# A change to a kernel

A Trainium2 kernel in Tile for eight cores. Each change is traced through the code before it is run; then its result is given, and at the end why.

## The inputs

From the reference program:

~~~python
kernel_name = 'mk_adj_preln_d2_adj_r2_7ee320'
~~~

The reference program's inputs, by name, type and shape, before any split over the cores:

~~~text
x: bfloat16 [8192, 128]
adj: bfloat16 [8192, 8192]
L0_gnn_W: bfloat16 [128, 128]
L0_gnn_b: bfloat16 [128]
L1_gnn_gcn_w: bfloat16 [128, 128]
L1_gnn_gcn_b: bfloat16 [128]
L1_gnn_ln_g: bfloat16 [128]
L1_gnn_ln_b: bfloat16 [128]
L1_gnn_w_in: bfloat16 [128, 512]
L1_gnn_conv_w: bfloat16 [256, 4]
L1_gnn_conv_b: bfloat16 [256]
L1_gnn_w_xp: bfloat16 [256, 40]
L1_gnn_w_dt: bfloat16 [8, 256]
L1_gnn_b_dt: bfloat16 [256]
L1_gnn_A_log: bfloat16 [256, 16]
L1_gnn_D_skip: bfloat16 [256]
L1_gnn_w_out: bfloat16 [256, 128]
~~~

## The kernel

This version passes the check below. Lines that stand in the diff are not repeated here, as marked.

~~~python
from collections import deque
import numpy as np
import concourse.bass as bass
import concourse.tile as tile
from concourse import mybir
from concourse.masks import make_identity
BF = mybir.dt.bfloat16
F32 = mybir.dt.float32
AF = mybir.ActivationFunctionType
ALU = mybir.AluOpType
PSUM = bass.MemoryType.PSUM
def input_shard_spec():
    return {}
def kernel(tc, ins, outs):
    nc = tc.nc
    V, S, G, T = nc.vector, nc.scalar, nc.gpsimd, nc.tensor
    x, adj, out = ins["x"], ins["adj"], outs[0]
    W0, b0 = ins["L0_gnn_W"], ins["L0_gnn_b"]
    gcn_w, gcn_b = ins["L1_gnn_gcn_w"], ins["L1_gnn_gcn_b"]
    ln_g, ln_b = ins["L1_gnn_ln_g"], ins["L1_gnn_ln_b"]
    w_in, conv_w, conv_b = ins["L1_gnn_w_in"], ins["L1_gnn_conv_w"], ins["L1_gnn_conv_b"]
    w_xp, w_dt, b_dt = ins["L1_gnn_w_xp"], ins["L1_gnn_w_dt"], ins["L1_gnn_b_dt"]
# ... lines 23 to 29 stand in the diff
    rv = [nc.dram_tensor(f"rv{b}", [4, 16, 8, 128], BF, kind="Internal") for b in range(8)]
    bcr = [nc.dram_tensor(f"bcr{b}", [32, 8, 128], BF, kind="Internal") for b in range(8)]
    oall = [nc.dram_tensor(f"oall{b}", [8, 128, 128], BF, kind="Internal") for b in range(8)]
    mask_c = nc.inline_tensor(np.array([[0.0]] + [[1.0]] * 7, np.float32))
    per = tc.alloc_tile_pool(name="per", bufs=1)
    big = tc.alloc_tile_pool(name="big", bufs=1)
    BB = 64 * 128 * 2
    adjT = [big.tile([128, 64, NB[w] * 128], BF, name=f"adjT{w}", offset=waves[w][0] * BB) for w in range(NW)]
    haloT = per.tile([128, 64, 24], BF, name="haloT")
    h2all = per.tile([128, 8, 1024], BF, name="h2all")
    x1 = per.tile([128, 8, 128], F32, name="x1")
    ident = per.tile([128, 128], BF, name="ident")
    identf = per.tile([128, 128], F32, name="identf")
    yr = [per.tile([128, 2, 128], BF, name=f"yr{b}") for b in range(8)]
    drecv = [y[0:8, :, :].rearrange("p h t -> p (h t)").bitcast(F32) for y in yr]
    epsc = per.tile([128, 2], F32, name="epsc")
    WT = per.tile([128, 128], BF, name="WT")
    gw = per.tile([128, 128], BF, name="gw")
    b0bc = per.tile([128, 128], BF, name="b0bc")
    Wk = per.tile([128, 4, 256], BF, name="Wk")
    wz = per.tile([128, 256], BF, name="wz")
    wxp = per.tile([128, 2, 40], BF, name="wxp")
    wbc = per.tile([128, 2, 32], BF, name="wbc")
    wdt = per.tile([8, 256], BF, name="wdt")
    wo = per.tile([128, 2, 128], BF, name="wo")
    vec = per.tile([128, 14], F32, name="vec")
    vb = per.tile([128, 9], BF, name="vb")
    Asc = per.tile([128, 4], F32, name="Asc")
    mask = per.tile([128, 1], F32, name="mask")
    selY = per.tile([128, 32], BF, name="selY")
    Cm = per.tile([128, 128], BF, name="Cm")
    J1 = per.tile([128, 128], BF, name="J1")
    dinv_own = per.tile([128, 8], F32, name="dinv_own")
    dinv = per.tile([128, 8, 8], F32, name="dinv")
    h3h = per.tile([128, 24], BF, name="h3h")
    SO = 7 * BB
    wnat = big.tile([128, 128], BF, name="wnat", offset=SO)
    wxc = big.tile([128, 256], BF, name="wxc", offset=SO + 256)
    cwb = big.tile([128, 1024], BF, name="cwb", offset=SO + 768)
    av = big.tile([128, 4], BF, name="av", offset=SO + 2816)
    ae = big.tile([128, 4], F32, name="ae", offset=SO + 2848)
    gb, gv, bv = vec[:, 0:1], vec[:, 1:2], vec[:, 2:3]
    cb, ncb, zb, nzb, bdt, Dk = vec[:, 3:5], vec[:, 5:7], vec[:, 7:9], vec[:, 9:11], vec[:, 11:13], vb[:, 5:7]
    hp = tc.alloc_tile_pool(name="hp", bufs=1)
    hall = hp.tile([128, 8, 1024], BF, name="hall")
    xo = hp.tile([128, 8, 128], BF, name="xo")
# ... lines 76 to 82 stand in the diff
        V.memset(epsc[:, 0:1], 1e-5)
        V.memset(epsc[:, 1:2], 1e-9)
        V.memset(J1[:], 1.0 / 128)
        def rstd(dst, src, eps):
            S.activation(dst, src, AF.Ln, bias=epsc[:, 0:1] if eps == 1e-5 else epsc[:, 1:2])
            S.activation(dst, dst, AF.Exp, scale=-0.5)
        lp = tc.alloc_tile_pool(name="ln0", bufs=1)
        xv = x[:, :].rearrange("(b c p) m -> c p b m", c=8, p=128)
        nc.sync.dma_start(out=xo[:], in_=xv[bass.ds(pid, 1)].rearrange("c p b m -> (c p) b m"))
        def layer0_norm():
            st = lp.tile([128, 8, 6], F32, name="st")
            mv = lp.tile([128, 8, 2], F32, name="mv")
            nb = lp.tile([128, 8], F32, name="nb")
            for b in range(8):
                V.bn_stats(out=st[:, b, :], in_=xo[:, b, :])
                V.bn_aggr(out=mv[:, b, :], in_=st[:, b, :])
            rstd(mv[:, :, 1], mv[:, :, 1], 1e-5)
            V.scalar_tensor_tensor(nb[:], mv[:, :, 0], -1.0, mv[:, :, 1], op0=ALU.mult, op1=ALU.mult)
            for b in range(8):
                S.activation(h0[:, b, :], xo[:, b, :], AF.Relu, bias=nb[:, b:b + 1], scale=mv[:, b, 1:2])
            inc = cc.remote_dma_broadcast_einops(hall[:], h0[:].rearrange("p b f -> p (b f)"),
# ... lines 104 to 110 stand in the diff
            q.dma_start(out=wxc[:], in_=w_in[:, 0:256])
            q.dma_start(out=wz[:], in_=w_in[:, 256:512])
            q.dma_start(out=gw[:], in_=gcn_w[:, :])
            q.dma_start(out=wxp[:], in_=w_xp[:, :].rearrange("(h p) c -> p h c", h=2))
# ... lines 115 to 121 stand in the diff
            q.dma_start(out=vb[:, 3:5], in_=conv_b[:].rearrange("(h p) -> p h", h=2))
            q.dma_start(out=vb[:, 5:7], in_=D_skip[:].rearrange("(h p) -> p h", h=2))
            q.dma_start(out=vb[:, 7:9], in_=b_dt[:].rearrange("(h p) -> p h", h=2))
# ... lines 125 to 133 stand in the diff
            cwv = cwb[:].rearrange("p (c k) -> p k c", k=4)
            for k in range(4):
                G.tensor_tensor(Wk[:, k, :], wxc[:], cwv[:, k, :], op=ALU.mult)
            for h in range(2):
                for w in range(2):
                    G.tensor_copy(wbc[:, h, :].rearrange("p (g w i) -> p w g i", g=4, w=2)[:, w, :, :],
                                  wxp[:, h, 8 + 16 * w:24 + 16 * w].rearrange("p (g i) -> p g i", g=4))
            G.tensor_tensor(Cm[:], ident[:], J1[:], op=ALU.subtract)
            idv = ident[:].rearrange("p (g d) -> p g d", g=4)
            G.tensor_add(selY[:], idv[:, 0, :], idv[:, 1, :])
            G.tensor_add(selY[:], selY[:], idv[:, 2, :])
            G.tensor_add(selY[:], selY[:], idv[:, 3, :])
            G.tensor_copy(vec[:, 0:3], vb[:, 0:3])
            G.tensor_copy(bdt, vb[:, 7:9])
            S.activation(ae[:], av[:], AF.Exp)
            G.tensor_scalar(Asc[:], ae[:], -1.0, 0.0, op0=ALU.mult, op1=ALU.add)
        def setup_bias(ps):
            lb = vb[:, 2:3]
            for h in range(2):
                for tap in range(4):
                    T.matmul(ps[:, h:h + 1], lhsT=Wk[:, tap, h * 128:(h + 1) * 128], rhs=lb, start=(tap == 0), stop=(tap == 3))
            for h in range(2):
                T.matmul(ps[:, 2 + h:3 + h], lhsT=wz[:, h * 128:(h + 1) * 128], rhs=lb, start=True, stop=True)
            V.tensor_tensor(cb, ps[:, 0:2], vb[:, 3:5], op=ALU.add)
            V.tensor_copy(zb, ps[:, 2:4])
            V.tensor_scalar(ncb, cb, -1.0, 0.0, op0=ALU.mult, op1=ALU.add)
            V.tensor_scalar(nzb, zb, -1.0, 0.0, op0=ALU.mult, op1=ALU.add)
        adv = adj[:, :].rearrange("(b c p) m -> c b p m", c=8, p=128)
        adh = adj[:, :].rearrange("(a q) m -> a q m", q=128)
        acc0 = tc.alloc_tile_pool(name="acc0", bufs=1, space=PSUM)
        a0 = acc0.tile([128, 8, 128], F32, name="a0")
        npool = tc.alloc_tile_pool(name="nat", bufs=5)
        sm = tc.alloc_tile_pool(name="sm", bufs=2)
        tps = tc.alloc_tile_pool(name="tp", bufs=2, space=PSUM)
        dps = tc.alloc_tile_pool(name="dps", bufs=2, space=PSUM)
        def hblk(c, b):
            return hall[:, c, b * 128:(b + 1) * 128]
        def arhs(q, b):
            w, j = wof[b]
            return adjT[w][:, q, j * 128:(j + 1) * 128]
        started = set()
        def mm0(s, ib):
            for c in range(8):
                bank = ib // 4
                first = bank not in started
                started.add(bank)
                T.matmul(a0[:, ib, :], lhsT=hblk(c, s), rhs=arhs(s * 8 + c, ib),
                         start=first, stop=(s == 7 and c == 7), skip_group_check=True)
        pend = deque()
        def drain(n):
            while pend and n > 0:
                mm0(*pend.popleft())
                n -= 1
        dps_t = {}
        dsums = {}
# ... lines 189 to 202 stand in the diff
            acc = dsums[b][:, kc:kc + 1]
            jk = x1[:].rearrange("p b f -> p (b f)").bitcast(BF)
            if kc == 3:
                V.tensor_scalar(jk[:, 0:512], nt[:, 0:512], 1.0, 0.0, op0=ALU.mult, op1=ALU.add, accum_out=dsums[b][:, 3:4])
                d2 = sm.tile([128, 1], F32, name="dp2")
                dsums[b, 2] = d2
# ... lines 209 to 230 stand in the diff
            dsend = sm.tile([1, 128], F32, name="dsend")
            V.tensor_copy(dsend[:], dr[0:1, 0:128])
            inc = cc.remote_dma_broadcast_einops(drecv[b], dsend[:], remote_sem=sems[1 + b],
                                                 repeat="R p c -> S (R p) c")
            cc.wait_inc(sems[1 + b], inc, acquire=[drecv[b]])
        def recv_d(b):
            dr = dps_t[b]
            T.transpose(dr[:, 128:136], drecv[b], identf[0:8, 0:8])
            V.tensor_copy(dinv[:, b, :], dr[:, 128:136])
            for c in range(8):
                V.tensor_scalar(hblk(c, b), hblk(c, b), dinv[:, b, c:c + 1], 0.0, op0=ALU.mult, op1=ALU.add)
            if b == 7:
                return
            for s in range(b + 1):
# ... lines 245 to 311 stand in the diff
                sl = slice(p * 256, p * 256 + 256)
# ... lines 313 to 377 stand in the diff
                for j in range(nb_):
# ... lines 379 to 393 stand in the diff
                                       op0=ALU.add, op1=ALU.mult)
            dbc = ps.tile([128, 2, 256], F32, name="dbc", tag="D")
            for h in range(2):
                T.matmul(dbc[0:8, 0, 0:n], lhsT=wxp[:, h, 0:8], rhs=u[:, h, 0:nb_, :], start=(h == 0), stop=(h == 1))
            for h in range(2):
                T.matmul(dbc[0:32, 1, 0:n], lhsT=wbc[:, h, :], rhs=u[:, h, 0:nb_, :], start=(h == 0), stop=(h == 1))
# ... lines 400 to 521 stand in the diff
    per.release()
~~~

## The check

Each version is built for the chip and then run in the instruction-level simulator with its race detector on. The run must end, and the outputs must be finite and agree with the reference within bounds. A version can fail by a data race, a semaphore race, a deadlock, NaN or inf, wrong values, a read of memory that it has not written, or a refusal by the build. The simulator fills memory that was never written with NaN and refuses most reads of bytes that still belong to an earlier tile. Tile gives a tile its slot at its first write; tiles of one tag take their slots in the order in which the code first writes them, while other ready work may be reordered; a deadlock over slots is found when the kernel is built. The race detector takes semaphore waits and drains, with what follows from them, as order. Queue order serves between TensorE's matmuls and transposes, except in the row-tile case below; on another engine it does not order a compute instruction's write after an earlier compute instruction's read, whatever the distance. It also counts as data races, when nothing orders them, two engines on one PSUM bank and 32-partition quadrant, reads included; two matmuls from different row tiles of one tiling mode into one bank and quadrant; and two Pool instructions in which different Q7 cores both read or both write the same 16 partitions, the cores being counted from each operand's start partition. A wait on an engine's compute instruction covers its earlier compute instructions. Most reads of SBUF or PSUM bytes last written under another tensor's name are refused, padding included.

## Change 1, to the kernel above

~~~diff
--- before.py
+++ after.py
@@ -23,7 +23,7 @@
     A_log, D_skip, w_out = ins["L1_gnn_A_log"], ins["L1_gnn_D_skip"], ins["L1_gnn_w_out"]
     S.preload_act_table_set("natural_log_exp_and_others")
     pid = nc.sync.partition_id()
-    waves = [[0], [1, 2], [3, 4], [5, 6], [7]]
+    waves = [[0], [1], [2, 3], [4, 5], [6, 7]]
     NW = len(waves)
     wof = {b: (w, j) for w, bl in enumerate(waves) for j, b in enumerate(bl)}
     NB = [len(bl) for bl in waves]
@@ -76,7 +76,7 @@
     h0 = hp.tile([128, 8, 128], BF, name="h0")
     shared = [hall[:], h2all[:]] + [y[:] for y in yr]
     shared += [t[:, :, :, :] for t in rv] + [t[:, :, :] for t in bcr] + [t[:, :, :] for t in oall]
-    with tc.collective(replica_groups=[list(range(8))], shared_outs=shared, sems=13 + 4 * 8) as cc:
+    with tc.collective(replica_groups=[list(range(8))], shared_outs=shared, sems=13 + 4 * 8) as cc, tc.manual_schedule():
         sems = list(cc.sems)
         make_identity(nc, ident[:])
         make_identity(nc, identf[:])
@@ -104,7 +104,7 @@
                                                  remote_sem=sems[0], repeat="R p c -> S p R c")
             cc.wait_inc(sems[0], inc, acquire=[hall[:]])
         def load_weights():
-            q = nc.sync
+            q = nc.gpsimd
             q.dma_start(out=wnat[:], in_=W0[:, :])
             q.dma_start(out=b0bc[:], in_=b0[:].unsqueeze(0).to_broadcast([128, 128]))
             q.dma_start(out=cwb[:], in_=conv_w[:, :].rearrange("c k -> (c k)").unsqueeze(0).to_broadcast([128, 1024]))
@@ -115,7 +115,7 @@
             q.dma_start(out=wdt[:], in_=w_dt[:, :])
             q.dma_start(out=wo[:], in_=w_out[:, :].rearrange("(h p) c -> p h c", h=2))
         def load_vecs():
-            q = nc.sync
+            q = nc.gpsimd
             q.dma_start(out=vb[:, 0:1], in_=gcn_b[:].unsqueeze(1))
             q.dma_start(out=vb[:, 1:2], in_=ln_g[:].unsqueeze(1))
             q.dma_start(out=vb[:, 2:3], in_=ln_b[:].unsqueeze(1))
@@ -125,9 +125,9 @@
             Av = A_log[:, :].rearrange("(h s p) (g i) -> s h g p i", h=2, s=8, g=4)
             for g in range(4):
                 for h in range(2):
-                    q.dma_start(out=av[g * 32 + h * 16:g * 32 + h * 16 + 16, :],
+                    nc.sync.dma_start(out=av[g * 32 + h * 16:g * 32 + h * 16 + 16, :],
                                 in_=Av[bass.ds(pid, 1), h, g, :, :].rearrange("s p i -> (s p) i"))
-            q.dma_start(out=mask[:], in_=mask_c[bass.ds(pid, 1), :].to_broadcast([128, 1]))
+            nc.sync.dma_start(out=mask[:], in_=mask_c[bass.ds(pid, 1), :].to_broadcast([128, 1]))
         def setup_compute(ps):
             T.transpose(ps[:, 0:64].bitcast(BF), wnat[:], ident[:])
             V.tensor_copy(WT[:], ps[:, 0:64].bitcast(BF))
@@ -189,14 +189,14 @@
         def load(b, kc):
             nt = npool.tile([128, 2048], BF, name="nt")
             cs = slice(kc * 2048, kc * 2048 + 2048)
-            if b < 8:
-                nc.sync.dma_start(out=nt[:], in_=adv[bass.ds(pid, 1), b, :, cs].rearrange("a p m -> (a p) m"))
-            else:
-                nc.sync.dma_start(out=nt[0:3, :], in_=adh[bass.ds((pid + 63) % 64, 1), 125:128, cs].rearrange("a p m -> (a p) m"))
-                for bb in range(1, 8):
-                    nc.sync.dma_start(out=nt[3 * bb:3 * bb + 3, :],
-                                      in_=adh[bass.ds(pid + 8 * bb - 1, 1), 125:128, cs].rearrange("a p m -> (a p) m"))
+            nc.sync.dma_start(out=nt[:], in_=adv[bass.ds(pid, 1), b, :, cs].rearrange("a p m -> (a p) m"))
             return nt
+        hnat = big.tile([24, 8192], BF, name="hnat", offset=6 * BB)
+        def load_halo():
+            nc.sync.dma_start(out=hnat[0:3, :], in_=adh[bass.ds((pid + 63) % 64, 1), 125:128, :].rearrange("a p m -> (a p) m"))
+            for bb in range(1, 8):
+                nc.sync.dma_start(out=hnat[3 * bb:3 * bb + 3, :],
+                                  in_=adh[bass.ds(pid + 8 * bb - 1, 1), 125:128, :].rearrange("a p m -> (a p) m"))
         def degree(b, kc, nt):
             if kc == 0:
                 dsums[b] = sm.tile([128, 4], F32, name="dp")
@@ -209,22 +209,28 @@
                 S.activation(jk[:, 512:2048], nt[:, 512:2048], AF.Copy, accum_out=d2[:])
             else:
                 S.activation(jk, nt[:], AF.Copy, accum_out=acc)
+        pts = {}
         def transp(b, kc, nt):
+            pt = tps.tile([128, 16, 128], BF, name="pt")
+            pts[b, kc] = pt
             rows = 128 if b < 8 else 24
-            pt = tps.tile([128, 16, 128], BF, name="pt")
             for c in range(16):
-                T.transpose(pt[:, c, 0:rows], nt[0:rows, c * 128:(c + 1) * 128], ident[0:rows, 0:rows])
+                o = c * 128 + (kc * 2048 if b == 8 else 0)
+                T.transpose(pt[:, c, 0:rows], nt[0:rows, o:o + 128], ident[0:rows, 0:rows])
+        def evac(b, kc):
+            pt = pts.pop((b, kc))
             qs = slice(kc * 16, kc * 16 + 16)
             if b < 8:
                 w, j = wof[b]
                 V.tensor_copy(adjT[w][:, qs, j * 128:(j + 1) * 128], pt[:])
             else:
                 V.tensor_copy(haloT[:, qs, :], pt[:, :, 0:24])
-        def send_d(b):
+        def sum_d(b):
             dsum = sm.tile([128, 1], F32, name="dsum")
             V.tensor_reduce(out=dsum[:], in_=dsums[b][:], op=ALU.add, axis=mybir.AxisListType.X)
             V.tensor_tensor(dsum[:], dsum[:], dsums[b, 2][:], op=ALU.add)
             rstd(dinv_own[:, b:b + 1], dsum[:], 1e-9)
+        def send_d(b):
             dr = dps.tile([128, 136], F32, name="dr")
             dps_t[b] = dr
             T.matmul(dr[0:1, 0:128], lhsT=dinv_own[:, b:b + 1], rhs=identf[:], start=True, stop=True)
@@ -245,67 +251,70 @@
                 pend.append((s, b))
             for ib in range(b):
                 pend.append((b, ib))
-        seq = [(b, kc) for b in (0, 8, 1, 2, 3, 4, 5, 6, 7) for kc in range(4)]
         nts = {}
-        li = 0
-        def load_next():
-            nonlocal li
-            if li < len(seq):
-                if seq[li][0] == 8:
-                    for kc in range(4):
-                        nts[seq[li]] = load(*seq[li])
-                        li += 1
-                        break
-                else:
-                    nts[seq[li]] = load(*seq[li])
-                    li += 1
-        for _ in range(4):
-            load_next()
+        order = [(b, kc) for b in range(8) for kc in range(4)]
+        nload = 0
+        def load_upto(n):
+            nonlocal nload
+            while nload < min(n, 32):
+                nts[order[nload]] = load(*order[nload])
+                nload += 1
         layer0_norm()
+        load_upto(4)
+        load_halo()
         load_weights()
-        for (b, kc) in seq:
-            while (b, kc) not in nts:
-                load_next()
+        for t, (b, kc) in enumerate(order):
+            load_upto(t + 1)
             nt = nts.pop((b, kc))
+            if kc == 0 and b > 0:
+                sum_d(b - 1)
+            degree(b, kc, nt)
             transp(b, kc, nt)
-            if b < 8:
-                degree(b, kc, nt)
-            if b == 1 and kc == 0:
+            if kc == 0 and b > 0:
+                send_d(b - 1)
+            evac(b, kc)
+            load_upto(t + 5)
+            if t == 3:
                 load_vecs()
-            prev = {1: 0}.get(b, b - 1) if 1 <= b < 8 else None
-            if b == 2 and kc == 0:
+                for k2 in range(4):
+                    transp(8, k2, hnat)
+                    evac(8, k2)
+            if b == 2 and kc == 3:
                 setup_compute(dps.tile([128, 136], F32, name="dr"))
-            if b == 3 and kc == 0:
+            if b == 3 and kc == 3:
                 setup_bias(dps.tile([128, 136], F32, name="dr"))
-            if prev is not None:
-                if kc == 0:
-                    send_d(prev)
-                if kc == 2:
-                    recv_d(prev)
-            drain((len(pend) + 3) // 4 if kc >= 2 else (len(pend) + 1) // 2)
+            if kc == 2 and b > 0:
+                recv_d(b - 1)
+            left = {0: 2, 1: 1, 2: 4, 3: 3}[kc]
+            drain((len(pend) + left - 1) // left)
+        sum_d(7)
+        while len(pend) > 4:
+            drain(1)
         send_d(7)
         drain(100)
         for s in range(7):
             mm0(s, 7)
         recv_d(7)
-        tps_done = tps
-        ep = sm
         st = lp.tile([128, 8, 6], F32, name="st1")
         mv = lp.tile([128, 8, 2], F32, name="mv1")
         nb = lp.tile([128, 8], F32, name="nb1")
         h2 = h0
-        def epi(b):
-            s0 = ep.tile([128, 128], BF, name="s0")
-            S.activation(s0[:], a0[:, b, :], AF.Copy)
+        s0s = {}
+        def epi_a(b):
+            s0s[b] = sm.tile([128, 128], BF, name="s0")
+            S.activation(s0s[b][:], a0[:, b, :], AF.Copy)
+        def epi_b(b):
             po = dps.tile([128, 136], F32, name="dr")
-            T.matmul(po[:, 0:128], lhsT=s0[:], rhs=WT[:], start=True, stop=True)
-            tmp = ep.tile([128, 128], F32, name="tmp")
+            T.matmul(po[:, 0:128], lhsT=s0s[b][:], rhs=WT[:], start=True, stop=True)
+            tmp = sm.tile([128, 128], F32, name="tmp")
             V.scalar_tensor_tensor(tmp[:], po[:, 0:128], dinv_own[:, b:b + 1], b0bc[:], op0=ALU.mult, op1=ALU.add)
             V.scalar_tensor_tensor(x1[:, b, :], tmp[:], 0.0, xo[:, b, :], op0=ALU.max, op1=ALU.add)
             V.bn_stats(out=st[:, b, :], in_=x1[:, b, :])
             V.bn_aggr(out=mv[:, b, :], in_=st[:, b, :])
+        def epi_c(b):
             rstd(mv[:, b, 1:2], mv[:, b, 1:2], 1e-5)
             V.scalar_tensor_tensor(nb[:, b:b + 1], mv[:, b, 0:1], -1.0, mv[:, b, 1:2], op0=ALU.mult, op1=ALU.mult)
+        def epi_d(b):
             S.activation(h2[:, b, :], x1[:, b, :], AF.Relu, bias=nb[:, b:b + 1], scale=mv[:, b, 1:2])
             if b % 2 == 1:
                 p = b // 2
@@ -313,65 +322,68 @@
                 inc = cc.remote_dma_broadcast_einops(h2all[:, :, sl], h2[:, b - 1:b + 1, :].rearrange("p b f -> p (b f)"),
                                                      remote_sem=sems[9 + p], repeat="R p c -> S p R c")
                 cc.wait_inc(sems[9 + p], inc, acquire=[h2all[:, :, sl]])
-        for ib in range(8):
-            mm0(7, ib)
-            if ib >= 1:
-                epi(ib - 1)
-        epi(7)
+        for t in range(11):
+            if t < 8:
+                mm0(7, t)
+                epi_a(t)
+            if 0 <= t - 1 < 8:
+                epi_b(t - 1)
+            if 0 <= t - 2 < 8:
+                epi_c(t - 2)
+            if 0 <= t - 3 < 8:
+                epi_d(t - 3)
         for pool in (dps, tps, sm, npool, acc0, lp, hp):
             pool.release()
         fr = tc.alloc_tile_pool(name="fr", bufs=1)
         keep = tc.alloc_tile_pool(name="keep", bufs=1)
         sc = tc.alloc_tile_pool(name="sc", bufs=2)
         ps = tc.alloc_tile_pool(name="ps1", bufs=1, space=PSUM)
-        def norm_front(a1ap, n, out_h3):
-            s1 = fr.tile([128, 256], BF, name="s1")
-            S.activation(s1[:, 0:n], a1ap, AF.Copy)
-            hps = ps.tile([128, 256], F32, name="hps", tag="H", bufs=2)
-            T.matmul(hps[:, 0:n], lhsT=gw[:], rhs=s1[:, 0:n], start=True, stop=True)
-            hr = fr.tile([128, 256], BF, name="hr")
-            S.activation(hr[:, 0:n], hps[:, 0:n], AF.Relu, bias=gb)
-            yield
-            cen = ps.tile([128, 256], F32, name="cen", tag="H", bufs=2)
-            T.matmul(cen[:, 0:n], lhsT=Cm[:], rhs=hr[:, 0:n], start=True, stop=True)
-            sq = fr.tile([128, 256], BF, name="sq")
-            S.activation(sq[:, 0:n], cen[:, 0:n], AF.Square)
-            var = ps.tile([128, 256], F32, name="var", tag="H", bufs=2)
-            T.matmul(var[:, 0:n], lhsT=J1[:], rhs=sq[:, 0:n], start=True, stop=True)
-            rs = fr.tile([128, 256], F32, name="rs")
-            rstd(rs[:, 0:n], var[:, 0:n], 1e-5)
-            yield
-            V.scalar_tensor_tensor(out_h3, cen[:, 0:n], gv, rs[:, 0:n], op0=ALU.mult, op1=ALU.mult)
-        def halo_front():
-            a1 = ps.tile([128, 2, 128], F32, name="a1")
+        uD, sz = {}, {}
+        def front(w):
+            bl, nb_ = waves[w], NB[w]
+            n = nb_ * 128
+            m = n + 24 if w == 0 else n
+            a1 = ps.tile([128, 256], F32, name="a1")
             for q in range(64):
                 b, c = q // 8, q % 8
-                T.matmul(a1[:, 0, 0:24], lhsT=h2all[:, c, b * 128:(b + 1) * 128], rhs=haloT[:, q, :],
+                T.matmul(a1[:, 0:n], lhsT=h2all[:, c, b * 128:(b + 1) * 128], rhs=adjT[w][:, q, :],
                          start=(q == 0), stop=(q == 63))
-            hf = fr.tile([128, 24], F32, name="hf")
-            for _ in norm_front(a1[:, 0, 0:24], 24, hf[:]):
-                pass
-            V.tensor_scalar(hf[:, 0:3], hf[:, 0:3], bv, mask[:, 0:1], op0=ALU.add, op1=ALU.mult)
-            V.tensor_scalar(hf[:, 0:3], hf[:, 0:3], bv, 0.0, op0=ALU.subtract, op1=ALU.add)
-            V.tensor_copy(h3h[:], hf[:])
-        uD, sz, us = {}, {}, {}
-        def front(w):
-            nb_ = NB[w]
-            n = nb_ * 128
-            a1 = ps.tile([128, 2, 128], F32, name="a1")
-            a1f = a1[:].rearrange("p b t -> p (b t)")
-            for q in range(64):
-                b, c = q // 8, q % 8
-                T.matmul(a1f[:, 0:n], lhsT=h2all[:, c, b * 128:(b + 1) * 128], rhs=adjT[w][:, q, :],
-                         start=(q == 0), stop=(q == 63))
-                if q % 32 == 31:
+                if q == 31:
                     yield
+            if w == 0:
+                a1h = ps.tile([128, 256], F32, name="a1h", tag="H", bufs=2)
+                for q in range(64):
+                    b, c = q // 8, q % 8
+                    T.matmul(a1h[:, 0:24], lhsT=h2all[:, c, b * 128:(b + 1) * 128], rhs=haloT[:, q, :],
+                             start=(q == 0), stop=(q == 63))
+            yield
+            s1 = fr.tile([128, 256], BF, name="s1")
+            S.activation(s1[:, 0:n], a1[:, 0:n], AF.Copy)
+            if w == 0:
+                S.activation(s1[:, n:m], a1h[:, 0:24], AF.Copy)
+            hps = ps.tile([128, 256], F32, name="hps", tag="H", bufs=2)
+            T.matmul(hps[:, 0:m], lhsT=gw[:], rhs=s1[:, 0:m], start=True, stop=True)
+            hr = fr.tile([128, 256], BF, name="hr")
+            S.activation(hr[:, 0:m], hps[:, 0:m], AF.Relu, bias=gb)
+            cen = ps.tile([128, 256], F32, name="cen", tag="H", bufs=2)
+            T.matmul(cen[:, 0:m], lhsT=Cm[:], rhs=hr[:, 0:m], start=True, stop=True)
+            sq = fr.tile([128, 256], BF, name="sq")
+            S.activation(sq[:, 0:m], cen[:, 0:m], AF.Square)
+            var = ps.tile([128, 256], F32, name="var", tag="H", bufs=2)
+            T.matmul(var[:, 0:m], lhsT=J1[:], rhs=sq[:, 0:m], start=True, stop=True)
+            rs = fr.tile([128, 256], F32, name="rs")
+            rstd(rs[:, 0:m], var[:, 0:m], 1e-5)
+            yield
             h3 = fr.tile([128, 2, 131], BF, name="h3")
-            for j, b in enumerate(waves[w]):
-                G.tensor_copy(h3[:, j, 0:3], h3h[:, b * 3:b * 3 + 3])
-            gen = norm_front(a1f[:, 0:n], n, h3[:, 0:nb_, 3:131])
-            for _ in gen:
-                yield
+            if w == 0:
+                hf = fr.tile([128, 24], F32, name="hf")
+                V.scalar_tensor_tensor(hf[:], cen[:, n:m], gv, rs[:, n:m], op0=ALU.mult, op1=ALU.mult)
+                V.tensor_scalar(hf[:, 0:3], hf[:, 0:3], bv, mask[:, 0:1], op0=ALU.add, op1=ALU.mult)
+                V.tensor_scalar(hf[:, 0:3], hf[:, 0:3], bv, 0.0, op0=ALU.subtract, op1=ALU.add)
+                V.tensor_copy(h3h[:], hf[:])
+            V.scalar_tensor_tensor(h3[:, 0:nb_, 3:131], cen[:, 0:n].rearrange("p (j t) -> p j t", t=128), gv,
+                                   rs[:, 0:n].rearrange("p (j t) -> p j t", t=128), op0=ALU.mult, op1=ALU.mult)
+            V.tensor_copy(h3[:, 0:nb_, 0:3], h3h[:, bl[0] * 3:bl[0] * 3 + nb_ * 3].rearrange("p (j r) -> p j r", r=3))
             xc = ps.tile([128, 2, 2, 128], F32, name="xc")
             zp = ps.tile([128, 2, 2, 128], F32, name="zp")
             for h in range(2):
@@ -379,15 +391,15 @@
                     for tap in range(4):
                         T.matmul(xc[:, h, j, :], lhsT=Wk[:, tap, h * 128:(h + 1) * 128], rhs=h3[:, j, tap:tap + 128],
                                  start=(tap == 0), stop=(tap == 3))
-            for h in range(2):
-                T.matmul(zp[:, h, 0:nb_, :], lhsT=wz[:, h * 128:(h + 1) * 128], rhs=h3[:, 0:nb_, 3:131], start=True, stop=True)
             e1 = fr.tile([128, 2, 2, 128], F32, name="e1")
             e1v = e1[:, :, 0:nb_, :]
             for h in range(2):
                 S.activation(e1[:, h, 0:nb_, :], xc[:, h, 0:nb_, :], AF.Exp, scale=-1.0, bias=ncb[:, h:h + 1])
-            yield
             S.activation(e1v, e1v, AF.Ln, bias=1.0)
             S.activation(e1v, e1v, AF.Exp, scale=-1.0)
+            for h in range(2):
+                T.matmul(zp[:, h, 0:nb_, :], lhsT=wz[:, h * 128:(h + 1) * 128], rhs=h3[:, 0:nb_, 3:131], start=True, stop=True)
+            yield
             u = fr.tile([128, 2, 2, 128], BF, name="u")
             for h in range(2):
                 V.scalar_tensor_tensor(u[:, h, 0:nb_, :], xc[:, h, 0:nb_, :], cb[:, h:h + 1], e1[:, h, 0:nb_, :],
@@ -400,122 +412,151 @@
             dtr = fr.tile([8, 256], BF, name="dtr")
             S.activation(dtr[:, 0:n], dbc[0:8, 0, 0:n], AF.Copy)
             bcs = fr.tile([32, 2, 128], BF, name="bcs")
-            V.tensor_copy(bcs[:, 0:nb_, :], dbc[0:32, 1, 0:n].rearrange("p (j t) -> p j t", t=128))
-            for j, b in enumerate(waves[w]):
+            S.activation(bcs[:, 0:nb_, :], dbc[0:32, 1, 0:n].rearrange("p (j t) -> p j t", t=128), AF.Copy)
+            for j, b in enumerate(bl):
                 sm_ = sems[14 + 4 * b]
                 inc = cc.remote_dma_broadcast_einops(bcr[b][:, :, :], bcs[:, j, :], remote_sem=sm_, repeat="R p t -> S p R t")
                 cc.wait_inc(sm_, inc, acquire=[bcr[b][:, :, :]])
-            yield
             dtp = ps.tile([128, 2, 256], F32, name="dtp", tag="D")
             for h in range(2):
                 T.matmul(dtp[:, h, 0:n], lhsT=wdt[:, h * 128:(h + 1) * 128], rhs=dtr[:, 0:n], start=True, stop=True)
             ab = fr.tile([128, 2, 256], F32, name="ab")
-            rl = fr.tile([128, 2, 256], F32, name="rl")
+            rl = fr.tile([128, 2, 256], F32, name="rl", tag="e1")
             for h in range(2):
                 S.activation(ab[:, h, 0:n], dtp[:, h, 0:n], AF.Abs, bias=bdt[:, h:h + 1])
             S.activation(ab[:, :, 0:n], ab[:, :, 0:n], AF.Exp, scale=-1.0)
-            for h in range(2):
-                V.tensor_scalar(rl[:, h, 0:n], dtp[:, h, 0:n], bdt[:, h:h + 1], 0.0, op0=ALU.add, op1=ALU.max)
             S.activation(ab[:, :, 0:n], ab[:, :, 0:n], AF.Ln, bias=1.0)
             yield
+            for h in range(2):
+                V.tensor_scalar(rl[:, h, 0:n], dtp[:, h, 0:n], bdt[:, h:h + 1], 0.0, op0=ALU.add, op1=ALU.max)
             dtw = fr.tile([128, 4, 2, 128], BF, name="dtw")
             V.tensor_tensor(dtw[:, 0:2, 0:nb_, :], ab[:, :, 0:n].rearrange("p h (j t) -> p h j t", t=128),
                             rl[:, :, 0:n].rearrange("p h (j t) -> p h j t", t=128), op=ALU.add)
             V.tensor_tensor(dtw[:, 2:4, 0:nb_, :], dtw[:, 0:2, 0:nb_, :], u[:, :, 0:nb_, :], op=ALU.mult)
-            for j, b in enumerate(waves[w]):
+            for j, b in enumerate(bl):
                 sm_ = sems[13 + 4 * b]
                 inc = cc.remote_dma_broadcast_einops(rv[b][:, :, :, :], dtw[:, :, j, :], remote_sem=sm_,
                                                      rearrange="R (S p) q t -> S q p R t", sizes=dict(p=16))
                 cc.wait_inc(sm_, inc, acquire=[rv[b][:, :, :, :]])
+            e2 = fr.tile([128, 2, 2, 128], F32, name="e2", tag="e1")
+            e2v = e2[:, :, 0:nb_, :]
+            for h in range(2):
+                S.activation(e2[:, h, 0:nb_, :], zp[:, h, 0:nb_, :], AF.Exp, scale=-1.0, bias=nzb[:, h:h + 1])
+            S.activation(e2v, e2v, AF.Ln, bias=1.0)
+            S.activation(e2v, e2v, AF.Exp, scale=-1.0)
             yield
             uD[w] = keep.tile([128, 2, nb_, 128], BF, name=f"uD{w}")
             sz[w] = keep.tile([128, 2, nb_, 128], BF, name=f"sz{w}")
             for h in range(2):
-                G.tensor_tensor(uD[w][:, h, :, :], u[:, h, 0:nb_, :], Dk[:, h:h + 1].unsqueeze(2).to_broadcast([128, nb_, 128]), op=ALU.mult)
-            e2 = fr.tile([128, 2, 2, 128], F32, name="e2", tag="e1")
-            e2v = e2[:, :, 0:nb_, :]
-            for h in range(2):
-                S.activation(e2[:, h, 0:nb_, :], zp[:, h, 0:nb_, :], AF.Exp, scale=-1.0, bias=nzb[:, h:h + 1])
-            S.activation(e2v, e2v, AF.Ln, bias=1.0)
-            S.activation(e2v, e2v, AF.Exp, scale=-1.0)
-            for h in range(2):
                 V.scalar_tensor_tensor(sz[w][:, h, :, :], zp[:, h, 0:nb_, :], zb[:, h:h + 1], e2[:, h, 0:nb_, :],
                                        op0=ALU.add, op1=ALU.mult)
-        hprev = [None] * 4
-        def scan(w):
-            nb_ = NB[w]
-            for j, b in enumerate(waves[w]):
-                rvv = rv[b][:, :, :, :].rearrange("(x h) p r t -> (h p) x (r t)", x=2)
-                bcv = bcr[b][:, :, :].rearrange("(g w i) r t -> g w i (r t)", w=2, g=4)
+            for h in range(2):
+                G.tensor_tensor(uD[w][:, h, :, :], u[:, h, 0:nb_, :], Dk[:, h:h + 1].unsqueeze(2).to_broadcast([128, nb_, 128]), op=ALU.mult)
+            yield
+        hst = {}
+        blk = {}
+        def scan_load(b):
+            rvv = rv[b][:, :, :, :].rearrange("(x h) p r t -> (h p) x (r t)", x=2)
+            bcv = bcr[b][:, :, :].rearrange("(g w i) r t -> g w i (r t)", w=2, g=4)
+            dwt = sc.tile([128, 2, 1024], BF, name="dwt")
+            BC = big.tile([128, 2, 4, 1024], BF, name=f"BC{b}", offset=(b % 2) * 2 * BB)
+            for wq in range(2):
+                for g in range(4):
+                    nc.sync.dma_start(out=BC[g * 32:g * 32 + 32, wq, :, :],
+                                      in_=bcv[g, wq].unsqueeze(0).to_broadcast([32, 4, 1024]))
+                if wq == 0:
+                    for g in range(4):
+                        nc.sync.dma_start(out=dwt[g * 32:g * 32 + 32, :, :], in_=rvv)
+            blk[b] = (dwt, BC)
+        ats, hcs, bbs = {}, {}, {}
+        def step_exp(n):
+            b, i = n // 4, n % 4
+            ats[n] = big.tile([128, 1024], F32, name=f"a{n}", offset=BB + (n % 2) * 4096)
+            S.activation(ats[n][:], blk[b][0][:, 0, :], AF.Exp, scale=Asc[:, i:i + 1])
+        def on_pool(n):
+            return n % 5 in (1, 3)
+        def step_bb(n, eng):
+            b, i = n // 4, n % 4
+            bbs[n] = sc.tile([128, 1024], BF, name="bb")
+            eng.tensor_tensor(bbs[n][:], blk[b][0][:, 1, :], blk[b][1][:, 0, i, :], op=ALU.mult)
+        def step_scan(n):
+            b, i = n // 4, n % 4
+            if n not in bbs:
+                step_bb(n, V)
+            if b % 2 == 0:
+                h_ = sc.tile([128, 1024], BF, name=f"h{i}", bufs=1)
+            else:
+                h_ = big.tile([128, 1024], BF, name=f"hb{n}", offset=BB + 8192 + i * 2048)
+            init = 0.0 if b == 0 else hst[n - 4][:, 1023:1024]
+            V.tensor_tensor_scan(h_[:], ats[n][:], bbs[n][:], init, op0=ALU.mult, op1=ALU.add)
+            hst[n] = h_
+            hcs[n] = sc.tile([128, 1024], BF, name="hc")
+            G.tensor_tensor(hcs[n][:], h_[:], blk[b][1][:, 1, i, :], op=ALU.mult)
+        yps = {}
+        def step_y(n):
+            b, i = n // 4, n % 4
+            if i == 0:
+                yps[b] = ps.tile([32, 2, 512], F32, name="yp")
+            yp = yps[b]
+            for q in range(2):
+                T.matmul(yp[:, q, :], lhsT=selY[:], rhs=hcs[n][:, q * 512:(q + 1) * 512], start=(i == 0), stop=(i == 3))
+            if i == 3:
                 ysb = sc.tile([32, 8, 128], BF, name="ysb", bufs=1)
-                dwt = sc.tile([128, 2, 1024], BF, name="dwt")
-                dtt, wt = dwt[:, 0, :], dwt[:, 1, :]
-                BC = big.tile([128, 2, 4, 1024], BF, name=f"BC{b}", offset=(b % 2) * BB)
-                for g in range(4):
-                    nc.sync.dma_start(out=dwt[g * 32:g * 32 + 32, :, :], in_=rvv)
-                for wq in range(2):
-                    for g in range(4):
-                        nc.sync.dma_start(out=BC[g * 32:g * 32 + 32, wq, :, :],
-                                          in_=bcv[g, wq].unsqueeze(0).to_broadcast([32, 4, 1024]))
-                yp = ps.tile([32, 2, 512], F32, name="yp")
-                for i in range(4):
-                    a = big.tile([128, 1024], F32, name=f"a{b}_{i}", offset=2 * BB + (i % 2) * 4096)
-                    S.activation(a[:], dtt, AF.Exp, scale=Asc[:, i:i + 1])
-                    bb = sc.tile([128, 1024], BF, name="bb", bufs=1)
-                    V.tensor_tensor(bb[:], wt, BC[:, 0, i, :], op=ALU.mult)
-                    if b % 2 == 0:
-                        h_ = sc.tile([128, 1024], BF, name=f"h{i}", bufs=1)
-                    else:
-                        h_ = big.tile([128, 1024], BF, name=f"hb{b}_{i}", offset=2 * BB + 8192 + i * 2048)
-                    init = 0.0 if hprev[i] is None else hprev[i][:, 1023:1024]
-                    V.tensor_tensor_scan(h_[:], a[:], bb[:], init, op0=ALU.mult, op1=ALU.add)
-                    hprev[i] = h_
-                    hc = sc.tile([128, 1024], BF, name="hc")
-                    G.tensor_tensor(hc[:], h_[:], BC[:, 1, i, :], op=ALU.mult)
-                    for q in range(2):
-                        T.matmul(yp[:, q, :], lhsT=selY[:], rhs=hc[:, q * 512:(q + 1) * 512],
-                                 start=(i == 0), stop=(i == 3))
-                    if i == 3:
-                        S.activation(ysb[:].rearrange("p r t -> p (r t)"),
-                                     yp[:].rearrange("p q t -> p (q t)"), AF.Copy)
-                        sm_ = sems[15 + 4 * b]
-                        inc = cc.remote_dma_broadcast_einops(yr[b][:], ysb[:], remote_sem=sm_,
-                                                             rearrange="R (h p) S t -> S (R p) h t", sizes=dict(h=2))
-                        cc.wait_inc(sm_, inc, acquire=[yr[b][:]])
-                    yield
-        def tail(w):
-            nb_ = NB[w]
-            for j, b in enumerate(waves[w]):
-                gt = fr.tile([128, 2, 128], BF, name="gt")
-                V.tensor_tensor(gt[:], yr[b][:], uD[w][:, :, j, :], op=ALU.add)
-                V.tensor_tensor(gt[:], gt[:], sz[w][:, :, j, :], op=ALU.mult)
-                op_ = ps.tile([128, 128], F32, name="op", tag="D")
-                for h in range(2):
-                    T.matmul(op_[:], lhsT=gt[:, h, :], rhs=wo[:, h, :], start=(h == 0), stop=(h == 1))
-                ob = fr.tile([128, 128], BF, name="ob")
-                V.tensor_tensor(ob[:], op_[:], x1[:, b, :], op=ALU.add)
-                sm_ = sems[16 + 4 * b]
-                inc = cc.remote_dma_broadcast_einops(oall[b][:, :, :], ob[:], remote_sem=sm_, repeat="R p f -> S R p f")
-                cc.wait_inc(sm_, inc, acquire=[oall[b][:, :, :]])
-                nc.sync.dma_start(out=out[b * 1024:(b + 1) * 1024, :].rearrange("(p r) f -> p (r f)", p=128),
-                                  in_=oall[b][:, :, :].rearrange("r p c -> (r p c)").rearrange("(q z) -> q z", q=128))
-        def run(gen):
-            for _ in gen:
-                pass
-        halo_front()
-        run(front(0))
-        run(front(1))
-        for w in range(NW):
-            nxt = front(w + 2) if w + 2 < NW else None
-            for n, _ in enumerate(scan(w)):
-                if n == 1 and w >= 1:
-                    tail(w - 1)
-                if nxt is not None:
-                    for _ in range(2 if NB[w] == 1 else 1):
-                        next(nxt, None)
-            if nxt is not None:
-                run(nxt)
-        tail(NW - 1)
+                S.activation(ysb[:].rearrange("p r t -> p (r t)"), yp[:].rearrange("p q t -> p (q t)"), AF.Copy)
+                sm_ = sems[15 + 4 * b]
+                inc = cc.remote_dma_broadcast_einops(yr[b][:], ysb[:], remote_sem=sm_,
+                                                     rearrange="R (h p) S t -> S (R p) h t", sizes=dict(h=2))
+                cc.wait_inc(sm_, inc, acquire=[yr[b][:]])
+        def tail(b):
+            w, j = wof[b]
+            gt = fr.tile([128, 2, 128], BF, name="gt")
+            V.tensor_tensor(gt[:], yr[b][:], uD[w][:, :, j, :], op=ALU.add)
+            V.tensor_tensor(gt[:], gt[:], sz[w][:, :, j, :], op=ALU.mult)
+            op_ = ps.tile([128, 128], F32, name="op", tag="H", bufs=2)
+            for h in range(2):
+                T.matmul(op_[:], lhsT=gt[:, h, :], rhs=wo[:, h, :], start=(h == 0), stop=(h == 1))
+            ob = fr.tile([128, 128], BF, name="ob")
+            V.tensor_tensor(ob[:], op_[:], x1[:, b, :], op=ALU.add)
+            sm_ = sems[16 + 4 * b]
+            inc = cc.remote_dma_broadcast_einops(oall[b][:, :, :], ob[:], remote_sem=sm_, repeat="R p f -> S R p f")
+            cc.wait_inc(sm_, inc, acquire=[oall[b][:, :, :]])
+        def store(b):
+            nc.sync.dma_start(out=out[b * 1024:(b + 1) * 1024, :].rearrange("(p r) f -> p (r f)", p=128),
+                              in_=oall[b][:, :, :].rearrange("r p c -> (r p c)").rearrange("(q z) -> q z", q=128))
+        fronts = [front(w) for w in range(NW)]
+        def stages(*ws):
+            for w in ws:
+                next(fronts[w], None)
+        stages(0, 0, 0, 0, 0)
+        stages(1)
+        stages(0)
+        stages(1)
+        stages(0, 1)
+        scan_load(0)
+        stages(2, 1)
+        todo = deque([(2, 1), (1,), (1, 2), (2,), (2,), (2,), (2,)] + [(3,)] * 7 + [(4,)] * 7)
+        step_exp(0)
+        for n in range(32):
+            b, i = n // 4, n % 4
+            step_scan(n)
+            if n + 1 < 32:
+                step_exp(n + 1)
+                if on_pool(n + 1):
+                    step_bb(n + 1, G)
+            if n >= 1:
+                step_y(n - 1)
+            if todo:
+                stages(*todo.popleft())
+            if i == 1 and b + 1 < 8:
+                scan_load(b + 1)
+            if i == 1 and b >= 2:
+                store(b - 2)
+            if i == 3 and b >= 1:
+                tail(b - 1)
+        step_y(31)
+        store(6)
+        tail(7)
+        store(7)
         for pool in (ps, sc, keep, fr):
             pool.release()
     big.release()
~~~

### Trace

1. The hunks in order.
   - `waves` becomes [0],[1],[2,3],[4,5],[6,7], so `adjT` offsets are 0, BB, 2BB, 4BB, 6BB (BB = 16384 B).
   - `tc.manual_schedule()` joins the collective context.
   - Weight and vector DMAs move to `nc.gpsimd`; `av` and `mask`, indexed by `pid`, stay on sync.
   - `load` loses the halo branch; `hnat` [24, 8192] sits at 6BB.
   - `transp` splits off `evac`; `send_d` splits off `sum_d`.
   - The block loop and the epilogue are re-staggered.
   - `front` absorbs the halo; `a1h` and `op` use tag "H", `rl` uses tag "e1".
   - The scan is split into load/exp/bb/scan/y. BC moves to (b%2)*2*BB, `a`/`hb` to BB, and `bb` gets two slots. A staged driver replaces the old loop.

2. Staging in `big`. `hnat` covers [6BB, 7BB) and `wnat`..`ae` start at 7BB; `adjT[4]` covers [6BB, 8BB). Is a staged tile still needed when `adjT[4]` gets its bytes? Its first write is `evac(6,0)`, t=24. `hnat` is last read by `transp(8, 3, hnat)` at t=3. The printed staging reads are in `setup_compute`, t=11. Both come earlier. The eight DMAs fill rows 0..23, exactly those read by `nt[0:rows, o:o + 128]`, with o up to 3*2048+15*128 = 8064, ending at 8192.

3. Queue change. Every printed `q` transfer keeps its access pattern. SWDGE is legal for plain copies. `Av[bass.ds(pid, 1)...]` and `mask_c[bass.ds(pid, 1)...]` name `nc.sync`, the engine on which `pid` was read. Vector loads are issued at t=3, before `setup_compute` at t=11 and `setup_bias` at t=15.

4. `npool`, five slots, in program order. `load_upto(4)` fills 0..3; at t=0 `load_upto(5)` takes slot 4; at t=1 load 5 takes slot 0, whose `degree` and `transp` were at t=0. In general load t+4 follows the last reads of tile t-1. At t=27 load 31 ends the series. No load waits for a later instruction.

5. PSUM in the first phase. `pt` is 4096 B, two banks, times two = 4; `dr` 2; `a0` 2; total 8. Does a held `dr` block another? `send_d(b-1)` at kc=0 writes it, `recv_d(b-1)` at kc=2 ends it, and the setup tiles come at kc=3. For `pt`, each `transp` is followed by its `evac` before the next `transp`.

6. Accumulation coverage. `recv_d(b)` at block b+1, kc=2 queues (s,b) for s<=b and (b,ib) for ib<b; block b was evacuated completely by then. After b=6, 13 pairs are queued: 4 drained at kc=2, 3 at kc=3, leaving 6. Two more go in the while loop, and `drain(100)` empties the rest. Then (s,7) for s<7 and (7,t) for t=0..7. All 64 pairs occur once, and `started` still gives one start per bank. This matters because, as the Trainium skill's PSUM page says, `first_mm` clears bits over the whole bank, and later matmuls overwrite clear columns.

7. Degree and epilogue. `sum_d(b-1)` precedes `degree(b,0)`, and `dsums` has two slots. `epi_a(t)` writes `s0` slot t%2; tile t-2 was read by `epi_b(t-2)` at trip t-1. `epi_c` and `epi_d` trail by one each, and t=10 runs `epi_d(7)`, so all four h2 pairs are sent, on sems[9..12].

8. `front` has seven yields: half q; half q plus `a1h`; norm; xc/e1/zp; u..ab; dtw/rv/e2; uD/sz. The driver gives wave 0 five, then one, then one. Wave 1 gets three before `scan_load(0)`, one after, then n=0,1,2. Wave 2 gets one, then n=0,2,3,4,5,6. Waves 3 and 4 take n=7..13 and 14..20. Every stage runs.

9. Could a tag stall in written order? Phase-two banks: a1 1, H 2, xc 1, zp 1, D 1, yp 2 = 8. On H, wave 0 writes a1h, hps, cen, var alternately. cen takes a1h's slot after `s1` copied it; var takes hps's after `hr`. cen stays live until stage 4; between stages 3 and 4 no other H tile is written. Wave 1 has only wave 2's stage 1 between, and the tails fall at n=7, 11, 15 and on, while waves 3 and 4 hold cen over n=9..10 and 16..17. `a1` of wave 2 stage 1 follows wave 1's `s1` read.

10. Tag e1: e1 is read by `u` in stage 5; `rl` is first written in stage 6, read by `dtw`, then `e2` is written and read in stage 7. Wave 1's e1 (stage 4) comes after wave 0's stage 7; wave 2's stage 4 (n=3) follows wave 1's stage 7 (n=2). zp follows the same pattern. The slot is taken at first write, so `rl`'s early `tile()` call does no harm.

11. Halo values. m = 152; s1 columns 128..151 hold the halo, and hps/cen/var/rs span m. `h3h` is written in wave 0 and read per wave as bl[0]*3, nb_*3 columns. For wave 4 that is 18..23. The mask algebra is unchanged. Each VectorE instruction here has one PSUM tensor input.

12. Scan bytes in `big`. BC0 at [0,BB) over `adjT[0]`, whose reads end in wave 0 stage 2. a/hb at [BB,2BB) over `adjT[1]`, read last in wave 1 stage 2, before `step_exp(0)`. BC1 at [2BB,3BB) over `adjT[2]`: is wave 2 finished? Its second half runs at n=0, and `scan_load(1)` is at n=1. `adjT[3]` at 4BB is untouched. a{n+2} is written after scan n; two a tiles take 8192 B, four hb tiles the other 8192.

13. Producers before consumers. rv[1] is broadcast in wave 1 stage 6 at n=1, just before `scan_load(1)` in that trip. rv[2] and rv[3] are sent at n=5, where `scan_load(2)` follows `stages`. Wave 3 sends at n=12, needed at 13; wave 4 at 19, needed at 21. `step_exp(4)` at n=3 finds `blk[1]`.

14. Scan rings. bb n+1 on Pool reuses bb n-1 after scan n-1; hc n+2 follows `step_y(n)`, emitted in trip n+1; dwt b+1 at n=4b+1 follows block b-1. Pool and Vector form no cycle, since Pool's bb(n+1) needs no later scan. All Pool operands start at partition 0. yp of block b+1 follows the ysb copy. `tail(b-1)` at i=3 follows its yr send at n=4b; `store(b-2)` follows tail; stores 6 and 7 close the list.

15. SBUF growth. `bb` adds 2048 B in `sc`; `rl` on tag e1 removes 2048 B from `fr`; `keep` still holds eight blocks. The second-phase total is the same as in the passing code. `hnat` lies inside `big`.

16. Semaphore use is still one per transfer, highest index 16+28 = 44 of 45, with every send written before its wait. Lines 189 to 202 and the engine placing of `wait_inc` are unseen.

17. No fault was found. The riskiest new access is BC1 over `adjT[2]`, closed by `todo` entry (2, 1) running before `scan_load(b + 1)` at n=1. The residual risk is a slot cycle under fixed order, which steps 4, 5, 9, 10 and 14 did not show. The forecast is a pass.

Verdict before the run: it passes the check (chance of passing: 77 in 100).

### Result

The version passed the check.

## Why change 1 passed

A near version deadlocked:

~~~text
concourse.bass_interp.DeadlockException: Deadlock detected!
Tile op_2710 (needed by I-2711, InstMatmult from kernel.py::517) is waiting for a slot of tag 'D' of pool 'ps1' (bufs=1); all of that tag's slots are held by dtp_2698.
If the tiles on a line above must be live at the same time, raise bufs= for their tag or give some of them another tag.
Core 0, ins I-2712, InstMatmult from kernel.py::517 deadlocked waiting for instruction I-2711, InstMatmult from kernel.py::517 to start in instruction I-2712
Core 0, ins I-2714, InstTensorTensor from kernel.py::519 deadlocked waiting for instruction I-2712, InstMatmult from kernel.py::517 to complete in instruction I-2714
[cut]
~~~

From that version to this one:

~~~diff
--- before.py
+++ after.py
@@ -513,5 +513,5 @@
             V.tensor_tensor(gt[:], yr[b][:], uD[w][:, :, j, :], op=ALU.add)
             V.tensor_tensor(gt[:], gt[:], sz[w][:, :, j, :], op=ALU.mult)
-            op_ = ps.tile([128, 128], F32, name="op", tag="D")
+            op_ = ps.tile([128, 128], F32, name="op", tag="H", bufs=2)
             for h in range(2):
                 T.matmul(op_[:], lhsT=gt[:, h, :], rhs=wo[:, h, :], start=(h == 0), stop=(h == 1))
@@ -539,8 +539,4 @@
         for n in range(32):
             b, i = n // 4, n % 4
-            if i == 1 and b + 1 < 8:
-                scan_load(b + 1)
-            if i == 1 and b >= 2:
-                store(b - 2)
             step_scan(n)
             if n + 1 < 32:
@@ -552,4 +548,8 @@
             if todo:
                 stages(*todo.popleft())
+            if i == 1 and b + 1 < 8:
+                scan_load(b + 1)
+            if i == 1 and b >= 2:
+                store(b - 2)
             if i == 3 and b >= 1:
                 tail(b - 1)
~~~

The weak place is `tail(b - 1)` running between two stages of a later front. `dtp`, tag "D", is written in stage 5, but the `rl` reads now stand after the `yield`, in stage 6. For wave 3 these are n=11 and n=12, and `tail(1)` runs at n=11.

The near version gave `op` tag "D". Its message says op_2710, needed by I-2711, waits for D's only slot, held by dtp_2698; I-2714, a TensorTensor, waits on I-2712. The hunk begins at line 513, so line 519, where I-2714 stands, is the `ob` add. Vector's `rl` reads, which would free `dtp`, are written at n=12 and queue behind it. The message names neither the wave nor that last link; both follow from the code, since wave 3 is the only front with a tail between its stages 5 and 6. The slot rule comes from the message; the order comes from the code under `tc.manual_schedule()`.

`tag="H", bufs=2` prevents this: at n=11 wave 3's `cen` was last read in stage 4, n=10. Wave 4 holds `cen` over n=16..17, and tails fall at 15 and 19.

The earlier passing kernel also put `op` on D, but there `rl` read `dtp` before the `yield`.

The other moved lines put `scan_load(1)` at n=1 after wave 1's stage 6, which sends `rv[1]`, and `scan_load(2)` at n=5 after wave 2's. In the old place both loads stood ahead of those sends. `cc.wait_inc` here only declares a count to come, and reads of its `acquire=` buffers wait for that count only if they are written after it, so those loads would not have waited for `rv`. The message does not reach that fault, so its effect is not run.

On a chip. No chip run of this version is shown, and a pass in the simulator leaves that open.

The trace in hindsight. Step 9 decided it: tails at n=7, 11, 15 and on miss the `cen` holds on H. Step 13 closed the other moved lines. Step 9 did not walk D's `dtp` hold from stage 5 to 6, the risk the near version met, and step 17 ranked BC1 over `adjT[2]` above it.

Step 10 is false: "`e2` is written and read in stage 7". It is written in stage 6, before the `yield`, and read in stage 7 by `sz`.

Step 11 is false: "Each VectorE instruction here has one PSUM tensor input". The two `hf` updates and the `h3h` copies have none.

Step 16 is false where it says "Lines 189 to 202 and the engine placing of `wait_inc` are unseen": the diff's hunk at line 189 prints those lines, which hold `load` and the head of `degree`. Its other open point does not matter here, since `wait_inc` by default executes nothing and holds no engine.

The pass settles step 17's doubt about a slot cycle.

To carry over. When the reads of a one-slot PSUM tile move past a `yield` under a fixed schedule, list every tile of that tag written between the two stages, tails included, and check that each load still follows its send.
